# Whitening normalization, banded attention and routed feed-forward over image chunks

A Trainium2 kernel in raw Bass, and a series of changes to it. Each change is traced through the code, then its result is given.

The kernel first reads all image pairs through `x1`, where PE accumulates a Gram matrix and DVE column sums, and a preparation phase turns these into the whitening weights and posts `s_prep`. It then walks over `G` chunks in a software pipeline: step `g` of each engine works on chunk `g` and on the chunks up to six behind it, one for each stage, in loops of seven steps. PE writes the PSUM tensors `p01`, `p2`, `p34`, `p56` and `p7`, ACT and DVE read them out, and Pool does part of the elementwise work. A last phase reads the spilled chunks back and runs the feed-forward layers. The engines are ordered by semaphores, most of which count chunks during the walk, and the helper `wait` emits nothing for a static count of zero or less.

## The inputs

The reference program's inputs, by name, type and shape:

~~~text
x: float32 [16, 56, 56, 64]
L0_conv_gamma: float32 [1, 1, 1, 64]
L0_conv_beta: float32 [1, 1, 1, 64]
L1_attn_gamma: float32 [64]
L1_attn_beta: float32 [64]
L1_ffn_router_w: float32 [8, 64]
L1_ffn_w1: float32 [8, 64, 64]
L1_ffn_b1: float32 [8, 64]
L1_ffn_w2: float32 [8, 64, 64]
L1_ffn_b2: float32 [8, 64]
~~~

## The kernel

This version passes the check below. Parts that the changes do not touch are left out, as marked.

~~~python
import concourse.bass as bass
from concourse import mybir
from contextlib import ExitStack
H = 2
BLK = 64
NB = 7
CH = NB * BLK
C = 64
WIN = 16
KEYS = BLK + 2 * WIN
E = 8
PARTS = 3
CP = 32
M_GROUP = 16
ITERS = 5
EPS_W = 1e-5
EPS_LN = 1e-5
SLOT2 = [0, 1, 0, 1, 0, 1, 2]
SLOT3 = [0, 1, 2, 0, 1, 2, 3]
ROUTE_GEXP = 3
def hybrid_kernel(nc, x, g0, b0, g1, b1v, rw, w1, b1, w2, b2, k_eye, k_fold, k_group, k_block, k_band,
                  k_rank, k_sel, out):
    f32, bf16, f32r = mybir.dt.float32, mybir.dt.bfloat16, mybir.dt.float32r
    ALU, ACT, AX = mybir.AluOpType, mybir.ActivationFunctionType, mybir.AxisListType
    IMGS, HH, WW, _ = x.shape
    NP = IMGS // H
    TOK = HH * WW
    CPI = TOK // CH
    G = NP * CPI
    N = IMGS * TOK
    PTOK = H * TOK // 128
    assert CPI == 7 and G % 2 == 0 and PTOK * 128 == H * TOK
    SCALE = float(C) ** -0.5
# ... lines 34 to 37 left out
    spill = nc.dram_tensor("tn_spill", (G, 128, CH), f32).ap()
    ctx = ExitStack()
    with ctx:
        def sb(name, shape, dt=f32):
            return ctx.enter_context(nc.sbuf_tensor(name, shape, dt))
        def pb(name, shape):
            return ctx.enter_context(nc.psum_tensor(name, shape, f32))
        def sem(name):
            return ctx.enter_context(nc.semaphore(name))
# ... lines 47 to 65 left out
        ARENA = 9840
# ... lines 67 to 120 left out
        with nc.sbuf_tensor("yb", [128, 7, CH], f32) as yb:
# ... lines 122 to 162 left out
        def wait(eng, s, n):
            if not isinstance(n, int) or n > 0:
                eng.wait_ge(s, n)
        def walk(eng, step, period, chunks, skew):
            assert chunks % period == 0 and skew <= period
            for c in range(period):
                step(c, c, lambda d, c=c: d <= c)
            with eng.Fori(1, chunks // period) as i:
                for c in range(period):
                    step(i * period + c, c, lambda d: True)
            for c in range(skew):
                step(chunks + c, c, lambda d, c=c: d > c)
        def prv(c, d, n=7):
            return (c - d) % n
        def norms(has):
            lo = 0 if has(0) else 1 if has(3) else 2
            hi = 3 if has(4) else 2 if has(3) else 1
            return lo, hi
        def route_image(g, c):
            im = g // 7 - (1 if c == 6 else 2)
            return im if 0 <= im < NP and c != 5 else None
        blk = ctx.enter_context(nc.Block())
        @blk.sync
        def _(sp):
            sp.dma_start(x1[:, 0, :], x_pairs[0]).then_inc(s_x1[0], 16)
            sp.dma_start(x1[:, 1, :], x_pairs[1]).then_inc(s_x1[1], 16)
            for dst, src in ((eye[:, :], k_eye), (fold, k_fold), (group, k_group),
                             (block, k_block), (band[:, :], k_band),
                             (rank[:, :], k_rank.partition_broadcast(128)), (sel_f[:, :], k_sel),
                             (gam0, g0.rearrange("a b c d -> (a b c d)").partition_broadcast(64)),
                             (b2_f[:, H * C:], b0.rearrange("a b c d -> (a b c d)").partition_broadcast(128)),
                             (gam1[:, :], g1.partition_broadcast(128)),
                             (bet1[:, :], b1v.partition_broadcast(128))):
                sp.dma_start(dst, src).then_inc(s_const, 16)
            with sp.Fori(1, NP // 2) as i:
                for k in range(2):
                    n = i * 2
                    sp.wait_ge(s_gram, n + k - 1)
                    sp.wait_ge(s_colsum, n + k - 1)
                    sp.dma_start(x1[:, k, :], x_pairs[n + k]).then_inc(s_x1[k], 16)
            sp.wait_ge(s_gram, NP)
            sp.wait_ge(s_colsum, NP)
            def step(g, c, has):
                if has(0):
                    wait(sp, s_xt, g - 2)
                    for h in range(H):
                        sp.dma_start(x2[64 * h:64 * h + 64, SLOT3[c], :].rearrange("p (b c) -> p b c", b=NB),
                                     x_chunks[h, g]).then_inc(s_x2[c], 16)
            walk(sp, step, 7, G, 0)
            sp.wait_ge(s_xt, G)
            def step3(g, c, has):
                if has(0):
                    wait(sp, s_hi, g - 1)
                    wait(sp, s_lo, g - 1)
                    for d in range(2):
                        sp.dma_start(tdup[64 * d:64 * d + 64, c, :].rearrange("p (h n) -> p h n", h=H),
                                     spill[g].rearrange("(h p) n -> p h n", h=H)).then_inc(s_td[c], 16)
                if has(2):
                    wait(sp, s_fin, g - 1)
                    for h in range(H):
                        sp.dma_start(out_chunks[h, g - 2], fin[64 * h:64 * h + 64, c, :].rearrange("p (b c) -> p b c", b=NB))\
                          .then_inc(s_out[c], 16)
            for c in range(2):
                sp.wait_ge(s_sp[c], 16)
                step3(c, c, lambda d: d == 0)
            for k in range(3):
                spilled = sum(1 for c in range(7) if SLOT2[c] == k) * NP
                sp.wait_ge(s_sp[k], 16 * spilled)
            sp.wait_ge(s_s, G)
            with sp.Fori(1, G // 2) as i:
                for c in range(2):
                    step3(i * 2 + c, c, lambda d: True)
            for c in range(2):
                step3(G + c, c, lambda d: d > 0)
            for c in range(2):
                sp.wait_ge(s_out[c], 32 * (G // 2))
        @blk.gpsimd
        def _(pool):
# ... lines 241 to 251 left out
            v.memset(ones, 1.0)
            v.memset(v_s[:, :, :, :], 1.0).then_inc(s_zero, 1)
            pool.wait_ge(s_zero, 1)
            for h in range(H):
# ... lines 256 to 273 left out
            for p in range(PARTS):
# ... lines 275 to 278 left out
                pool.wait_ge(s_prep_pool, n)
            pool.wait_ge(s_prep, 1)
            for h in range(H):
                v.memset(qry[h], 0.0)
            v.memset(keys_t[:, 0, 0:WIN], 0.0)
            v.memset(keys_t[:, 6, WIN + CH:], 0.0).then_inc(s_zero, 1)
            def step(g, c, has):
                if has(5):
                    q, sl = g - 5, SLOT2[prv(c, 5)]
                    wait(pool, s_tn, q + 1)
                    v.tensor_tensor(resid[:, bass.ds(q * CH, CH)], t_s[:, sl].rearrange("p b c -> p (b c)"),
                                    tn_s[:, sl].rearrange("p b c -> p (b c)"), ALU.add).then_inc(s_res, 1)
                if has(2):
                    q = g - 2
                    wait(pool, s_p, q + 1)
                    pv = prob[:, :, :].rearrange("p h (b q) -> p (h b) q", b=NB)
                    v.tensor_tensor(pv, pv, band[:, :].unsqueeze(1).to_broadcast([KEYS, H * NB, BLK]),
                                    ALU.mult).then_inc(s_pm, 1)
                if has(3):
                    q, cq = g - 3, prv(c, 3)
                    sl = SLOT2[cq]
                    wait(pool, s_t, q + 1)
                    v.tensor_tensor(t_s[:, sl], t_s[:, sl], gam1[:, :].unsqueeze(1).to_broadcast([128, NB, C]),
                                    ALU.mult).then_inc(s_tp, 1)
                    wait(pool, s_tp, q + 1)
                    wait(pool, s_yb, q + 1)
                    v.tensor_tensor(t_s[:, sl], t_s[:, sl], yb[:, cq].rearrange("p (b c) -> p b c", b=NB),
                                    ALU.add).then_inc(s_t2, 1)
                if has(0):
                    wait(pool, s_xc, g + 1)
                    ybc = yb[:, c].rearrange("p (b c) -> p b c", b=NB)
                    v.tensor_tensor(ybc, ybc, bet1[:, :].unsqueeze(1).to_broadcast([128, NB, C]), ALU.add).then_inc(s_yb, 1)
            walk(pool, step, 7, G, 5)
            pool.wait_ge(s_s, G)
            v.memset(ct_s, 0.0)
            v.memset(cparts, 0.0).then_inc(s_zero, 1)
        @blk.scalar
        def _(act):
            a = nc.scalar
            a.preload_act_table_set("natural_log_exp_and_others")
            act.wait_ge(s_weights, 16 * (4 + H * (1 + PARTS)))
            a.activation(w1_hi[:, :], w1_f, ACT.Copy).then_inc(s_ca, 1)
            act.wait_ge(s_cd, 10)
            a.activation(small1[0:64, 3:4], small1[0:64, 0:1], ACT.Ln).then_inc(s_ca, 1)
            act.wait_ge(s_ca, 2)
            a.activation(small1[0:64, 4:5], small1[0:64, 3:4], ACT.Exp, scale=-0.5).then_inc(s_ca, 1)
            act.wait_ge(s_prep, 1)
            def step(g, c, has):
                if has(0):
                    wait(act, s_xt, g + 1)
                    wait(act, s_y, g)
                    a.activation(xt_s[:, :], p01[:, 0, 0:CH], ACT.Identity, bias=neg_mean[:, :]).then_inc(s_xts, 1)
                if has(6):
                    q, cq = g - 6, prv(c, 6)
                    wait(act, s_l, q + 1)
                    if cq == 0:
                        before = q // 7 - 1 if isinstance(q, int) else cur["period"] - 1
                        if not isinstance(before, int) or before >= 0:
                            wait(act, s_top, before * 17 + 1)
                    a.activation(logits[:, cq * NB:(cq + 1) * NB, :], p2[:, CH:CH + NB * E].rearrange("p (b e) -> p b e", b=NB),
                                 ACT.Copy).then_inc(s_ls, 1)
                if has(0):
                    wait(act, s_y, g + 1)
                    wait(act, s_t2, g - 6)
                    a.activation(yb[:, c, :], p01[:, 1, 0:CH], ACT.Copy).then_inc(s_ys, 1)
                if has(1):
                    q, cq = g - 1, prv(c, 1)
                    wait(act, s_xnt, q + 1)
                    wait(act, s_s, q - 1)
                    if isinstance(q, int) and q == 0:
                        act.wait_ge(s_zero, 2)
                    for h in range(H):
                        r = slice(64 * h, 64 * h + 64)
                        a.activation(qry[h][r, SLOT2[cq], :], p2[r, 0:CH], ACT.Copy)
                    if cq < 6:
                        a.activation(keys_t[:, cq + 1, 0:WIN], p2[:, CH - WIN:CH], ACT.Copy)
                    if cq > 0:
                        a.activation(keys_t[:, cq - 1, WIN + CH:], p2[:, 0:WIN], ACT.Copy)
                    a.activation(keys_t[:, cq, WIN:WIN + CH], p2[:, 0:CH], ACT.Copy).then_inc(s_xnts, 1)
                if has(3):
                    q = g - 3
                    wait(act, s_o, q + 1)
                    wait(act, s_w, g)
                    a.activation(sq[:, :, :], p7[:, 0:NB * (C + 1)].rearrange("p (b c) -> p b c", b=NB),
                                 ACT.Square).then_inc(s_sq, 1)
                if has(5):
                    q, sl = g - 5, SLOT2[prv(c, 5)]
                    wait(act, s_tnt, q + 1)
                    wait(act, s_l, q - 1)
                    if not isinstance(q, int) or q >= 2:
                        uses = sum(1 for k in range(prv(c, 5)) if SLOT2[k] == sl)
                        per = sum(1 for k in range(7) if SLOT2[k] == sl)
                        n = (q - prv(c, 5)) // 7 * per + uses if isinstance(q, int) else None
                        if n is None:
                            n = spill_count(q, prv(c, 5), per, uses)
                        wait(act, s_sp[sl], 16 * n)
                    a.activation(tnt_s[:, sl, :], p01[:, 0, 0:CH], ACT.Copy).then_inc(s_tnts, 1)
                    wait(act, s_tnts, q + 1)
                    act.dma_start(spill[q], tnt_s[:, sl, :]).then_inc(s_sp[sl], 16)
                if has(2):
                    q = g - 2
                    wait(act, s_vt, q + 1)
                    wait(act, s_o, q)
                    for k, (lo, n) in enumerate(((0, 4), (4, 3))):
                        last = a.activation(v_s[:, lo:lo + n, :, 0:C],
                                            p56[0:KEYS, k, 0:n * 128].rearrange("p (b h c) -> p b h c", b=n, h=H),
                                            ACT.Copy)
                    last.then_inc(s_vs, 1)
                im = image_routed(g, c)
                if c == ROUTE_GEXP and im is not None:
                    wait(act, s_gap, im + 1)
                    a.activation(top[:, 3, :], top[:, 2, :], ACT.Exp).then_inc(s_gexp, 1)
                lo, hi = norms(has)
                if lo < hi:
                    wait(act, s_w, g + 1)
                    a.activation(sm[:, 6, lo:hi, :], sm[:, 5, lo:hi, :], ACT.Ln).then_inc(s_ln, 1)
                    wait(act, s_ln, g + 1)
                    a.activation(sm[:, 7, lo:hi, :], sm[:, 6, lo:hi, :], ACT.Exp, scale=-0.5).then_inc(s_r, 1)
                if has(2):
                    q = g - 2
                    wait(act, s_s, q + 1)
                    a.activation(prob[:, :, :], p34[0:KEYS, :, 0:CH], ACT.Exp, scale=SCALE).then_inc(s_p, 1)
            cur = {}
            def spill_count(q, cq, per, uses):
                return cur["i"](cq) * per + uses
            def image_routed(g, c):
                return route_image(g, c) if isinstance(g, int) else cur["period"] - (1 if c == 6 else 2)
            def walk_act():
                for g in range(14):
                    step(g, g % 7, lambda d, g=g: d <= g)
                with act.Fori(2, G // 7) as i:
                    for c in range(7):
                        cur["i"] = lambda cq, c=c: i if cq <= c else i - 1
                        cur["period"] = i
                        step(i * 7 + c, c, lambda d: True)
                for c in range(7):
                    step(G + c, c, lambda d, c=c: d > c)
            walk_act()
            def gelu(g, c, j):
                u = g * 4 + j
                wait(act, s_h, u + 1)
                wait(act, s_gm, u - 1)
                a.activation(hid[:, j % 2, :].rearrange("p (h n) -> p h n", h=H),
                             (p34 if j % 2 == 0 else p56)[:, :, 0:CH], ACT.Gelu, bias=b1_s[:, j:j + 1]).then_inc(s_g, 1)
            def high(g, c):
                if isinstance(g, int) and g >= G:
                    return
                n = cur["round"](g)
                wait(act, s_td[c], 32 * n)
                wait(act, s_h, 4 * (g - 1))
                a.activation(thl[:, c], tdup[:, c].rearrange("p (h n) -> p h n", h=H), ACT.Copy).then_inc(s_hi, 1)
            def step3(g, c, has, i):
                if has(0):
                    gelu(g, c, 0)
                    gelu(g, c, 1)
                if has(1):
                    wait(act, s_l2, 4 * g)
                    wait(act, s_tt, g - 1)
                    a.activation(y3, p2[:, 0:CH], ACT.Copy).then_inc(s_y3s, 1)
                if has(0):
                    gelu(g, c, 2)
                    if not (isinstance(g, int) and g + 1 >= G):
                        cur["round"] = lambda _: (i + 1 if c == 0 else i + 2)
                        high(g + 1, 1 - c)
                    gelu(g, c, 3)
            cur["round"] = lambda _: 1
            high(0, 0)
            step3(0, 0, lambda d: d <= 0, 0)
            act.wait_ge(s_gap, NP)
            a.activation(top[:, 3, :], top[:, 2, :], ACT.Exp).then_inc(s_gexp, 1)
            step3(1, 1, lambda d: d <= 1, 0)
# ... lines 450 to 456 left out
        def _(dve):
            v = nc.vector
            n_cd = [0]
            def link(ins):
                n_cd[0] += 1
                ins.then_inc(s_cd, 1)
                dve.wait_ge(s_cd, n_cd[0])
            for k in range(2):
                dve.wait_ge(s_x1[k], 16)
                v.tensor_reduce(colsum[:, k, :], x1[:, k, :].rearrange("p (t c) -> p c t", c=C), AX.X, ALU.add).then_inc(s_colsum, 1)
            for n in range(2, NP):
                dve.wait_ge(s_x1[n % 2], 16 * (n // 2 + 1))
                v.tensor_reduce(colsum[:, n, :], x1[:, n % 2, :].rearrange("p (t c) -> p c t", c=C), AX.X, ALU.add).then_inc(s_colsum, 1)
            dve.wait_ge(s_colsum, NP)
            for k in range(2):
                last = v.tensor_reduce(colsum2[:, k, :], colsum.rearrange("p n c -> p c n"), AX.X, ALU.add)
            link(last)
            dve.wait_ge(s_gram, NP)
            link(v.tensor_copy(gram, p34[:, 0, 0:C]))
            dve.wait_ge(s_cp, 1)
# ... lines 477 to 507 left out
            dve.wait_ge(s_prep_pool, 3 * PARTS - 1)
            v.tensor_copy(white[64:128, 1, :], p2[64:128, 0:C]).then_inc(s_prep, 1)
            T = NB * CPI
            def route(im, k):
                if k == 12:
                    wait(dve, s_gexp, im + 1)
                else:
                    wait(dve, s_top, im * 17 + (k + 1 if k < 12 else k))
                val = pick[:, 2]
                r = 0 if k < 6 else 1
                def over_e(x):
                    return x.unsqueeze(2).to_broadcast([128, T, E])
# ... lines 520 to 544 left out
                if k == 17:
                    v.tensor_tensor(comb[:, bass.ds(im * (T * E), T * E)].rearrange("p (t e) -> p t e", e=E),
                                    pick[:, 0], pick[:, 1], ALU.add).then_inc(s_comb, 1)
                    return
                ins.then_inc(s_top, 1)
            def per_block(x):
                return x.unsqueeze(2).to_broadcast([128, NB, C])
            def step(g, c, has):
# ... lines 553 to 557 left out
                if has(0):
                    wait(dve, s_ys, g + 1)
                    for b in range(NB):
                        last = v.bn_stats(st[:, 0, b, :], ybc[:, b, :])
# ... lines 562 to 565 left out
                if lo < hi:
                    last.then_inc(s_v, 1)
                    wait(dve, s_v, g * 4 + 1)
                    v.tensor_tensor(sm[:, 0, two, :], st[:, ab, :, 1], st[:, ab, :, 4], ALU.add)
# ... lines 570 to 591 left out
                if lo < hi:
                    wait(dve, s_r, g + 1)
                    v.tensor_tensor(sm[:, 8, lo:hi, :], sm[:, 5, lo:hi, :], sm[:, 7, lo:hi, :], ALU.mult).then_inc(s_n, 1)
                    wait(dve, s_n, g * 3 + 1)
                    v.scalar_tensor_tensor(sm[:, 8, lo:hi, :], sm[:, 8, lo:hi, :], -0.5, sm[:, 7, lo:hi, :], ALU.mult, ALU.mult).then_inc(s_n, 1)
                    wait(dve, s_n, g * 3 + 2)
                    v.scalar_tensor_tensor(sm[:, 9, lo:hi, :], sm[:, 8, lo:hi, :], 1.5, sm[:, 7, lo:hi, :], ALU.add, ALU.mult).then_inc(s_n, 1)
                if has(0):
                    wait(dve, s_xnt, g)
# ... lines 601 to 619 left out
                if has(6) and prv(c, 6) == 6:
                    wait(dve, s_ls, g - 5)
                    v.tensor_copy(pick[:, 2], logits[:, :, :]).then_inc(s_top, 1)
            cur = {}
            def walk_dve():
                for g in range(14):
                    step(g, g % 7, lambda d, g=g: d <= g)
                with dve.Fori(2, G // 7) as i:
                    cur["period"] = i
                    for c in range(7):
                        step(i * 7 + c, c, lambda d: True)
                for c in range(7):
                    step(G + c, c, lambda d, c=c: d > c)
            walk_dve()
            def ct_copy(g, c):
                wait(dve, s_ct, g + 1)
                v.tensor_copy(ct_s[0:H * CP, c, :], p7[0:H * CP, 0:CH]).then_inc(s_cts, 1)
            def low(g, c):
                wait(dve, s_hi, g + 1)
                v.tensor_tensor(thl[64:128, c], tdup[64:128, c].rearrange("p (h n) -> p h n", h=H),
                                thl[64:128, c].bitcast(f32), ALU.subtract).then_inc(s_lo, 1)
# ... lines 641 to 656 left out
            def gate(g, c, j):
                u = g * 4 + j
                wait(dve, s_g, u + 1)
                wait(dve, s_c, u + 1)
                wait(dve, s_l2, u - 1)
                v.tensor_tensor(gated[:, j % 2, :].rearrange("p (h n) -> p h n", h=H),
                                hid[:, j % 2, :].rearrange("p (h n) -> p h n", h=H),
                                p01[:, :, 0:CH], ALU.mult).then_inc(s_gm, 1)
            def step3(g, c, has, more=True, routing=((), (), (), ())):
                if has(0):
# ... lines 667 to 682 left out
                elif has(1):
                    finish(g - 1, 1 - c)
            def finish(q, cq):
                wait(dve, s_tt, q + 1)
                stored(dve, q, cq)
                v.tensor_tensor(fin[:, cq, :], p7[:, 0:CH], resid[:, bass.ds(q * CH, CH)], ALU.add).then_inc(s_fin, 1)
            def stored(eng, q, cq):
                if isinstance(q, int):
                    wait(eng, s_out[cq], 32 * (q // 2))
                else:
                    wait(eng, s_out[cq], 32 * cur["fin"])
            low(0, 0)
            dve.wait_ge(s_comb, NP - 1)
            dve.wait_ge(s_zero, 3)
            for k in range(5):
                parts_step(0, 0, k)
            ct_copy(0, 0)
            for g in range(4):
                routing = {0: ((3, 4), (5, 6), (7, 8), (9, 10, 11)), 1: ((12, 13), (14, 15), (16,), (17,))}
                step3(g, g % 2, lambda d, g=g: d <= g, routing=routing.get(g, ((), (), (), ())))
            dve.wait_ge(s_comb, NP)
            with dve.Fori(2, G // 2 - 1) as i:
                cur["fin"] = i - 1
# ... lines 706 to 712 left out
        def _(pe):
            t = nc.tensor
            for n in range(NP):
                pe.wait_ge(s_x1[n % 2], 16 * (n // 2 + 1))
                for k in range(PTOK):
                    hh = (n * PTOK + k) % 2
                    tile = x1[:, n % 2, k * C:(k + 1) * C]
                    last = t.matmul(p34[64 * hh:64 * hh + 64, 0, 0:C], tile, tile,
                                    start=(n * PTOK + k < 2), stop=(n * PTOK + k >= NP * PTOK - 2))
                last.then_inc(s_gram, 1)
            pe.wait_ge(s_const, 16 * 11)
            pe.wait_ge(s_zero, 1)
            pe.wait_ge(s_cd, 2)
            t.matmul(p2[:, 0:C], ones, colsum2[:, 0, :], start=True, stop=True)
            t.matmul(p2[:, C:C + 1], colsum2.rearrange("p a b -> p (a b)"), ones[:, 0:1], start=True, stop=True)
            t.matmul(p2[:, 2 * C:3 * C], fold, gram, start=True, stop=True).then_inc(s_cp, 1)
            pe.wait_ge(s_cd, 9)
            t.matmul(p7[0:64, 0:1], group, small1[0:64, 1:2], start=True, stop=True).then_inc(s_cp, 1)
            for it in range(ITERS - 1):
                pe.wait_ge(s_cd, 14 + 2 * it)
                t.matmul(p2[0:64, 0:2 * C], psig[0:64, 0, :], psig[0:64].rearrange("p a b -> p (a b)"),
                         start=True, stop=True).then_inc(s_cp, 1)
                pe.wait_ge(s_cd, 15 + 2 * it)
                t.matmul(p7[0:64, 0:C], pq[0:64, 0, :], pq[0:64, 1, :], start=True, stop=True).then_inc(s_cp, 1)
            pe.wait_ge(s_cd, 14 + 2 * (ITERS - 1) + 5)
            t.matmul(p2[:, 0:C], fold[0:64, :], rmat[0:64], start=True, stop=True).then_inc(s_cp, 1)
            pe.wait_ge(s_prep, 1)
            def flip(dst, src, weights, width=BLK, blocks=range(NB)):
                for b in blocks:
                    for h in range(H):
                        last = t.matmul(dst[64 * h:64 * h + 64, b * width:(b + 1) * width], src[:, b * BLK:(b + 1) * BLK],
                                        weights[:, h * width:(h + 1) * width], start=True, stop=True)
                return last
            def to_paired(dst, src):
                for b in range(NB // 2):
                    t.transpose(dst[:, b * 128:(b + 1) * 128], src[:, b * 128:(b + 1) * 128], eye[:, :])
                return flip(dst, src, eye, blocks=[NB - 1])
            def from_paired(dst, src, weights, width, bias=None):
                def product(region, stationary, moving, m):
                    if bias is not None:
                        t.matmul(region, ones_h[:, 0:m], bias[:, 0:m], start=True, stop=False)
                    return t.matmul(region, stationary, moving, start=bias is None, stop=True)
                for b in range(NB // 2):
                    product(dst[:, b * 2 * width:(b + 1) * 2 * width], src[:, b * 128:(b + 1) * 128], weights, 128)
                for h in range(H):
                    last = product(dst[64 * h:64 * h + 64, (NB - 1) * width:NB * width], src[:, (NB - 1) * BLK:CH],
                                   weights[:, h * width:(h + 1) * width], 64)
                return last
            def step(g, c, has):
                if has(0):
                    pe.wait_ge(s_x2[c], 32 * (g // 7 + 1) if isinstance(g, int) else 32 * (cur["i"] + 1))
                    wait(pe, s_tnts, g - 5)
                    to_paired(p01[:, 0], x2[:, SLOT3[c], :]).then_inc(s_xt, 1)
                if has(6):
                    q, sl = g - 6, SLOT2[prv(c, 6)]
                    wait(pe, s_tnts, q + 1)
                    wait(pe, s_xnts, min(g - 1, G) if isinstance(g, int) else g - 1)
                    wait(pe, s_ls, q)
                    from_paired(p2[:, CH:], tnt_s[:, sl, :], router[:, :, :].rearrange("p h e -> p (h e)"), E).then_inc(s_l, 1)
                if has(0):
                    wait(pe, s_ys, g)
                    wait(pe, s_xts, g + 1)
                    from_paired(p01[:, 1], xt_s[:, :], white[:, :, :].rearrange("p h c -> p (h c)"), C,
                                bias=bet0_rows).then_inc(s_y, 1)
                if has(1):
                    q = g - 1
                    wait(pe, s_xn, q + 1)
                    wait(pe, s_xnts, q)
                    wait(pe, s_ls, g - 5)
                    flip(p2, xn_s[:, :, :].rearrange("p b c -> p (b c)"), eye).then_inc(s_xnt, 1)
                if has(3):
                    q = g - 3
                    wait(pe, s_pm, q + 1)
                    wait(pe, s_vs, q + 1)
                    wait(pe, s_t, q)
                    for b in range(NB):
                        for h in range(H):
                            last = t.matmul(p7[64 * h:64 * h + 64, b * (C + 1):(b + 1) * (C + 1)],
                                            prob[:, h, b * BLK:(b + 1) * BLK], v_s[:, b, h, :], start=True, stop=True)
                    last.then_inc(s_o, 1)
                if has(5):
                    q, sl = g - 5, SLOT2[prv(c, 5)]
                    wait(pe, s_tn, q + 1)
                    if has(0):
                        wait(pe, s_xts, g + 1)
                    else:
                        wait(pe, s_tnts, q)
                    to_paired(p01[:, 0], tn_s[:, sl].rearrange("p b c -> p (b c)")).then_inc(s_tnt, 1)
                if has(2):
                    q, cq = g - 2, prv(c, 2)
                    wait(pe, s_xnts, q + 2 if has(1) else q + 1)
                    wait(pe, s_vs, q)
                    for b in range(NB):
                        last = t.transpose(p56[0:KEYS, b // 4, (b % 4) * 128:(b % 4 + 1) * 128],
                                           keys_t[:, cq, b * BLK:b * BLK + KEYS], eye[:, :])
                    last.then_inc(s_vt, 1)
                    wait(pe, s_p, q)
                    for b in range(NB):
                        for lo, hi in ((0, BLK), (BLK, KEYS)):
                            for h in range(H):
                                last = t.matmul(p34[lo:hi, h, b * BLK:(b + 1) * BLK],
                                                keys_t[:, cq, b * BLK + lo:b * BLK + hi],
                                                qry[h][:, SLOT2[cq], b * BLK:(b + 1) * BLK], start=True, stop=True)
                    last.then_inc(s_s, 1)
            cur = {}
            for c in range(7):
                step(c, c, lambda d, c=c: d <= c)
            with pe.Fori(1, G // 7) as i:
                cur["i"] = i
                for c in range(7):
                    step(i * 7 + c, c, lambda d: True)
            for c in range(7):
                step(G + c, c, lambda d, c=c: d > c)
            pe.wait_ge(s_p, G)
            pe.wait_ge(s_vs, G)
            pe.wait_ge(s_t, G)
            pe.wait_ge(s_ls, G)
            pe.wait_ge(s_xnts, G)
            def comb_t(g, c):
                wait(pe, s_cpt, g + 1)
                wait(pe, s_fin, g - 1)
                for b in range(NB // 2):
                    t.matmul(p7[0:H * CP, b * 128:(b + 1) * 128], cparts[:, c, 2 * b * CP:2 * (b + 1) * CP], eye_h[:, :],
                             start=True, stop=True)
                for h in range(H):
                    last = t.matmul(p7[CP * h:CP * h + CP, (NB - 1) * BLK:CH], cparts[:, c, (NB - 1) * CP:NB * CP],
                                    eye_h[:, 64 * h:64 * h + 64], start=True, stop=True)
                last.then_inc(s_ct, 1)
            def first_layer(g, c, j):
                u = g * 4 + j
                bank = p34 if j % 2 == 0 else p56
                if j == 0:
                    wait(pe, s_lo, g + 1)
                wait(pe, s_g, u - 1)
                for k, w in enumerate((w1_hi, w1_lo)):
                    for h in range(H):
                        last = t.matmul(bank[:, h, 0:CH], w[:, 128 * j:128 * (j + 1)], thl[:, c, h, :],
                                        start=(k == 0), stop=(k == 1))
                last.then_inc(s_h, 1)
            def spread(g, c, j):
                u = g * 4 + j
                if j == 0:
                    wait(pe, s_cts, g + 1)
                wait(pe, s_gm, u)
                for h in range(H):
                    last = t.matmul(p01[:, h, 0:CH], selector[:, (4 * h + j) * 128:(4 * h + j + 1) * 128],
                                    ct_s[:, c, :], start=True, stop=True)
                last.then_inc(s_c, 1)
            def second_layer(g, c, j):
                u = g * 4 + j
# ... lines 863 to 869 left out
                for h in range(H):
                    last = t.matmul(p2[64 * h:64 * h + 64, 0:CH], w2_s[:, j, :], gated[:, j % 2, h * CH:(h + 1) * CH],
                                    start=False, stop=(j == 3))
                last.then_inc(s_l2, 1)
            def back(g, more):
                wait(pe, s_y3s, g + 1)
                wait(pe, s_cts, g + 2 if more else g + 1)
                wait(pe, s_fin, g)
                to_paired(p7, y3).then_inc(s_tt, 1)
# ... lines 879 to 903 left out
_INS = ['x', 'L0_conv_gamma', 'L0_conv_beta', 'L1_attn_gamma', 'L1_attn_beta', 'L1_ffn_router_w', 'L1_ffn_w1',
        'L1_ffn_b1', 'L1_ffn_w2', 'L1_ffn_b2']
def _constants(n_tokens):
# ... lines 907 to 910 left out
    block = np.tile(grp * f((1.0 - EPS_W) / (n_tokens - 1.0)), (2, 1))
# ... lines 912 to 918 left out
    return {"eye": np.eye(128, dtype=f), "fold": np.tile(eye64, (2, 2)), "group": grp, "block": block,
            "band": band, "rank": np.arange(E, 0, -1).astype(f), "sel": sel.reshape(128, -1)}
def kernel(**inputs):
# ... lines 922 to 930 left out
    for name, a in named.items():
        a = _np.ascontiguousarray(a)
        arrays[f"in_{name}_dram"] = a
        args.append(nc.dram_tensor(f"in_{name}_dram", a.shape, _mybir.dt.from_np(a.dtype), kind="ExternalInput").ap())
    args.append(nc.dram_tensor("out_0_dram", shape, _mybir.dt.float32, kind="ExternalOutput").ap())
# ... lines 936 to 939 left out
~~~

## The check

Each version is built for the chip and then run in the instruction-level simulator with its race detector on. The run must end, and the outputs must be finite and agree with the reference within bounds. A version can fail by a data race (a PSUM bank conflict among them), a semaphore race, a deadlock, NaN or inf, wrong values, a read of memory that it has not written, or a refusal by the build. The simulator fills memory that was never written with NaN and refuses most reads of bytes that still belong to an earlier tile.

## Change 1, to the kernel above

~~~diff
--- before.py
+++ after.py
@@ -200,8 +200,7 @@
                     sp.wait_ge(s_gram, n + k - 1)
                     sp.wait_ge(s_colsum, n + k - 1)
                     sp.dma_start(x1[:, k, :], x_pairs[n + k]).then_inc(s_x1[k], 16)
-            sp.wait_ge(s_gram, NP)
-            sp.wait_ge(s_colsum, NP)
+            sp.wait_ge(s_prep, 1)
             def step(g, c, has):
                 if has(0):
                     wait(sp, s_xt, g - 2)
@@ -375,15 +374,6 @@
                     a.activation(tnt_s[:, sl, :], p01[:, 0, 0:CH], ACT.Copy).then_inc(s_tnts, 1)
                     wait(act, s_tnts, q + 1)
                     act.dma_start(spill[q], tnt_s[:, sl, :]).then_inc(s_sp[sl], 16)
-                if has(2):
-                    q = g - 2
-                    wait(act, s_vt, q + 1)
-                    wait(act, s_o, q)
-                    for k, (lo, n) in enumerate(((0, 4), (4, 3))):
-                        last = a.activation(v_s[:, lo:lo + n, :, 0:C],
-                                            p56[0:KEYS, k, 0:n * 128].rearrange("p (b h c) -> p b h c", b=n, h=H),
-                                            ACT.Copy)
-                    last.then_inc(s_vs, 1)
                 im = image_routed(g, c)
                 if c == ROUTE_GEXP and im is not None:
                     wait(act, s_gap, im + 1)
@@ -396,6 +386,13 @@
                     a.activation(sm[:, 7, lo:hi, :], sm[:, 6, lo:hi, :], ACT.Exp, scale=-0.5).then_inc(s_r, 1)
                 if has(2):
                     q = g - 2
+                    wait(act, s_vt, q + 1)
+                    wait(act, s_o, q)
+                    for k, (lo, n) in enumerate(((0, 4), (4, 3))):
+                        last = a.activation(v_s[:, lo:lo + n, :, 0:C],
+                                            p56[0:KEYS, k, 0:n * 128].rearrange("p (b h c) -> p b h c", b=n, h=H),
+                                            ACT.Copy)
+                    last.then_inc(s_vs, 1)
                     wait(act, s_s, q + 1)
                     a.activation(prob[:, :, :], p34[0:KEYS, :, 0:CH], ACT.Exp, scale=SCALE).then_inc(s_p, 1)
             cur = {}
@@ -814,6 +811,14 @@
                                                 keys_t[:, cq, b * BLK + lo:b * BLK + hi],
                                                 qry[h][:, SLOT2[cq], b * BLK:(b + 1) * BLK], start=True, stop=True)
                     last.then_inc(s_s, 1)
+                if has(6):
+                    q, sl = g - 6, SLOT2[prv(c, 6)]
+                    wait(pe, s_tnts, q + 1)
+                    if has(0):
+                        wait(pe, s_ys, g + 1)
+                    else:
+                        wait(pe, s_ls, q)
+                    from_paired(p01[:, 1], tnt_s[:, sl, :], router[:, :, :].rearrange("p h e -> p (h e)"), E).then_inc(s_l, 1)
             cur = {}
             for c in range(7):
                 step(c, c, lambda d, c=c: d <= c)
~~~

The change makes the sync queue wait for `s_prep` before the `x2` loads, moves ACT's `v_s` copies down beside the `prob` exponential, and adds a router product into `p01[:, 1]` at the end of the PE step. Two things are to be checked: whether `s_l` at `q + 1` still certifies the product that ACT reads from `p2`, and whether `s_prep` certifies every earlier read of `x1`.

In PE's step `g`, with `q = g - 6`, `from_paired(p2[:, CH:], ...)` increments `s_l`, and the added `from_paired(p01[:, 1], ...)` at the end of the step increments it again. After step 6 the count is 2, although only chunk 0 has been multiplied. ACT's step 7 has `q = 1`, so `wait(act, s_l, q + 1)` asks for 2 and passes. PE's step 7 meanwhile passes `s_tnts` at 2, `s_xnts` at 6 and `s_ls` at 1, all posted in ACT's step 6, and writes chunk 1's product into `p2[:, CH:]`. The newest PE post that ACT has waited for is `s_xt` at 8, ahead of that product. ACT's `logits` copy and PE's write therefore share the bank of `p2` unordered, the collision that the PSUM page of the Trainium skill describes.

`s_prep` is incremented by DVE's copy into `white[64:128, 1, :]`, behind `dve.wait_ge(s_colsum, NP)` and `dve.wait_ge(s_gram, NP)`. These count the reductions and the Gram matmuls that read `x1`, so this place holds and `p2` decides.

Verdict: it fails with a data race.

Result: the version failed with a data race.

~~~text
PsumBankConflict: PSUM bank conflict (core 0): Activation READ(p2) and the earlier PE WRITE(p2) both use PSUM bank 2, partitions 0-31, and nothing orders them: the earlier instruction is PE instruction #853 and engine Activation is only synchronized with PE instructions through #850. Two engines may not access one 2048-byte PSUM bank within the same 32-partition quadrant at the same time, reads included and whether or not their bytes overlap (here partitions 0-127 on PE and 0-127 on Activation): the bank is one single-ported RAM per partition and the hardware does not arbitrate. On trn2 the NEFF runs to completion and NRT reports TRAINIUM_NC_ERROR_TYPE_PSUM_COLLISION (NRT_EXEC_COMPLETED_WITH_ERR, code 1004), a colliding read can return corrupted data and a colliding Activation or DVE write is mostly dropped; measured for every pairing of a PE write, an Activation read or write and a DVE read or write in one block, clean across quadrants and across banks. Order the two with a semaphore wait, or put them on different banks. (neuron-cc's scheduler fences such pairs, in a pass concourse does not run; Tile serializes the accesses to each PSUM bank.)
[cut]
~~~

## Change 2, to the kernel above

~~~diff
--- before.py
+++ after.py
@@ -200,8 +200,7 @@
                     sp.wait_ge(s_gram, n + k - 1)
                     sp.wait_ge(s_colsum, n + k - 1)
                     sp.dma_start(x1[:, k, :], x_pairs[n + k]).then_inc(s_x1[k], 16)
-            sp.wait_ge(s_gram, NP)
-            sp.wait_ge(s_colsum, NP)
+            sp.wait_ge(s_prep, 1)
             def step(g, c, has):
                 if has(0):
                     wait(sp, s_xt, g - 2)
@@ -375,15 +374,6 @@
                     a.activation(tnt_s[:, sl, :], p01[:, 0, 0:CH], ACT.Copy).then_inc(s_tnts, 1)
                     wait(act, s_tnts, q + 1)
                     act.dma_start(spill[q], tnt_s[:, sl, :]).then_inc(s_sp[sl], 16)
-                if has(2):
-                    q = g - 2
-                    wait(act, s_vt, q + 1)
-                    wait(act, s_o, q)
-                    for k, (lo, n) in enumerate(((0, 4), (4, 3))):
-                        last = a.activation(v_s[:, lo:lo + n, :, 0:C],
-                                            p56[0:KEYS, k, 0:n * 128].rearrange("p (b h c) -> p b h c", b=n, h=H),
-                                            ACT.Copy)
-                    last.then_inc(s_vs, 1)
                 im = image_routed(g, c)
                 if c == ROUTE_GEXP and im is not None:
                     wait(act, s_gap, im + 1)
@@ -396,6 +386,13 @@
                     a.activation(sm[:, 7, lo:hi, :], sm[:, 6, lo:hi, :], ACT.Exp, scale=-0.5).then_inc(s_r, 1)
                 if has(2):
                     q = g - 2
+                    wait(act, s_vt, q + 1)
+                    wait(act, s_o, q)
+                    for k, (lo, n) in enumerate(((0, 4), (4, 3))):
+                        last = a.activation(v_s[:, lo:lo + n, :, 0:C],
+                                            p56[0:KEYS, k, 0:n * 128].rearrange("p (b h c) -> p b h c", b=n, h=H),
+                                            ACT.Copy)
+                    last.then_inc(s_vs, 1)
                     wait(act, s_s, q + 1)
                     a.activation(prob[:, :, :], p34[0:KEYS, :, 0:CH], ACT.Exp, scale=SCALE).then_inc(s_p, 1)
             cur = {}
~~~

The change replaces the sync queue's waits on `s_gram` and `s_colsum` by one on `s_prep`, and moves ACT's `v_s` copies below the norm activations. Two things are to be checked: whether `s_prep` at 1 implies that all reads of `x1` have ended, and whether ACT's wait on `s_w` at `g + 1` can be met before ACT posts `s_vs` for chunk `g - 2`.

`x1` is read by PE's Gram matmuls, whose last one for each pair increments `s_gram`, and by DVE's `tensor_reduce` calls, which increment `s_colsum`. DVE's stream has `dve.wait_ge(s_colsum, NP)` and `dve.wait_ge(s_gram, NP)` ahead of the copy into `white[64:128, 1, :]` that increments `s_prep`. Matmuls complete in program order, so `s_prep` at 1 contains both removed conditions. The eleven constant loads and all `x1` loads stand earlier on the sync queue, so the new wait holds back nothing that the preparation needs.

ACT's step `g` now brings `s_vs` to `g - 1` behind its wait on `s_w` at `g + 1`. The printed waits on `s_vs` are PE's, and in step `g` they ask for `g - 2`. The count `g - 1` is first asked for in step `g + 1`, right behind `wait(pe, s_pm, q + 1)` at the same count. Pool posts that behind `s_p` at `g - 1`, which ACT posted behind the same `s_w` wait before the move too. No new edge arises, and `p56` is rewritten only behind `s_vs` at `g - 1`.

Verdict: it passes the check.

Result: the version passed the check.

## Change 3, to the kernel above

~~~diff
--- before.py
+++ after.py
@@ -766,7 +766,6 @@
                 if has(6):
                     q, sl = g - 6, SLOT2[prv(c, 6)]
                     wait(pe, s_tnts, q + 1)
-                    wait(pe, s_xnts, min(g - 1, G) if isinstance(g, int) else g - 1)
                     wait(pe, s_ls, q)
                     from_paired(p2[:, CH:], tnt_s[:, sl, :], router[:, :, :].rearrange("p h e -> p (h e)"), E).then_inc(s_l, 1)
                 if has(0):
~~~

The change removes PE's wait on `s_xnts` ahead of the router product into `p2[:, CH:]`. Two things are to be checked: whether `s_tnts` at `q + 1` implies that ACT's copies out of `p2[:, 0:CH]` for chunk `g - 2` have finished, and whether the same order holds in the steps after `G`, where the removed wait was capped by `min`.

`s_tnts` at `q + 1`, which is `g - 5`, is posted by ACT's copy into `tnt_s` in step `g - 1`. In that ACT step the `has(1)` block, which copies chunk `g - 2` out of `p2[:, 0:CH]` and posts `s_xnts` at `g - 1`, is issued earlier. PE also holds the completion directly: in its own step `g - 1`, the `has(2)` block has `q = g - 3` and executes `wait(pe, s_xnts, q + 2 if has(1) else q + 1)`, which asks for `g - 1`. PE's step `g` comes after that wait, so the copies have ended before the router product starts. ACT's earlier read of `p2[:, CH:]` is still covered by `wait(pe, s_ls, q)`.

The removed wait asked for `G - 1` in step `G` and for `G` afterwards. Step `G - 1` waits for `(G - 3) + 2`, which is `G - 1`. Step `G` still has both blocks and waits for `(G - 2) + 2`, which is `G`, the final count. Every later router product stands behind that wait, so the drain keeps the same order.

Verdict: it passes the check.

Result: the version passed the check.

## Change 4, on top of change 2

~~~diff
--- before.py
+++ after.py
@@ -327,16 +327,6 @@
                     wait(act, s_xt, g + 1)
                     wait(act, s_y, g)
                     a.activation(xt_s[:, :], p01[:, 0, 0:CH], ACT.Identity, bias=neg_mean[:, :]).then_inc(s_xts, 1)
-                if has(6):
-                    q, cq = g - 6, prv(c, 6)
-                    wait(act, s_l, q + 1)
-                    if cq == 0:
-                        before = q // 7 - 1 if isinstance(q, int) else cur["period"] - 1
-                        if not isinstance(before, int) or before >= 0:
-                            wait(act, s_top, before * 17 + 1)
-                    a.activation(logits[:, cq * NB:(cq + 1) * NB, :], p2[:, CH:CH + NB * E].rearrange("p (b e) -> p b e", b=NB),
-                                 ACT.Copy).then_inc(s_ls, 1)
-                if has(0):
                     wait(act, s_y, g + 1)
                     wait(act, s_t2, g - 6)
                     a.activation(yb[:, c, :], p01[:, 1, 0:CH], ACT.Copy).then_inc(s_ys, 1)
@@ -395,6 +385,15 @@
                     last.then_inc(s_vs, 1)
                     wait(act, s_s, q + 1)
                     a.activation(prob[:, :, :], p34[0:KEYS, :, 0:CH], ACT.Exp, scale=SCALE).then_inc(s_p, 1)
+                if has(6):
+                    q, cq = g - 6, prv(c, 6)
+                    wait(act, s_l, q + 1)
+                    if cq == 0:
+                        before = q // 7 - 1 if isinstance(q, int) else cur["period"] - 1
+                        if not isinstance(before, int) or before >= 0:
+                            wait(act, s_top, before * 17 + 1)
+                    a.activation(logits[:, cq * NB:(cq + 1) * NB, :], p01[:, 1, 0:NB * E].rearrange("p (b e) -> p b e", b=NB),
+                                 ACT.Copy).then_inc(s_ls, 1)
             cur = {}
             def spill_count(q, cq, per, uses):
                 return cur["i"](cq) * per + uses
@@ -760,14 +759,7 @@
                     pe.wait_ge(s_x2[c], 32 * (g // 7 + 1) if isinstance(g, int) else 32 * (cur["i"] + 1))
                     wait(pe, s_tnts, g - 5)
                     to_paired(p01[:, 0], x2[:, SLOT3[c], :]).then_inc(s_xt, 1)
-                if has(6):
-                    q, sl = g - 6, SLOT2[prv(c, 6)]
-                    wait(pe, s_tnts, q + 1)
-                    wait(pe, s_xnts, min(g - 1, G) if isinstance(g, int) else g - 1)
-                    wait(pe, s_ls, q)
-                    from_paired(p2[:, CH:], tnt_s[:, sl, :], router[:, :, :].rearrange("p h e -> p (h e)"), E).then_inc(s_l, 1)
-                if has(0):
-                    wait(pe, s_ys, g)
+                    wait(pe, s_ls, g - 6)
                     wait(pe, s_xts, g + 1)
                     from_paired(p01[:, 1], xt_s[:, :], white[:, :, :].rearrange("p h c -> p (h c)"), C,
                                 bias=bet0_rows).then_inc(s_y, 1)
@@ -775,7 +767,6 @@
                     q = g - 1
                     wait(pe, s_xn, q + 1)
                     wait(pe, s_xnts, q)
-                    wait(pe, s_ls, g - 5)
                     flip(p2, xn_s[:, :, :].rearrange("p b c -> p (b c)"), eye).then_inc(s_xnt, 1)
                 if has(3):
                     q = g - 3
@@ -811,6 +802,14 @@
                                                 keys_t[:, cq, b * BLK + lo:b * BLK + hi],
                                                 qry[h][:, SLOT2[cq], b * BLK:(b + 1) * BLK], start=True, stop=True)
                     last.then_inc(s_s, 1)
+                if has(6):
+                    q, sl = g - 6, SLOT2[prv(c, 6)]
+                    wait(pe, s_tnts, q + 1)
+                    if has(0):
+                        wait(pe, s_ys, g + 1)
+                    else:
+                        wait(pe, s_ls, q)
+                    from_paired(p01[:, 1], tnt_s[:, sl, :], router[:, :, :].rearrange("p h e -> p (h e)"), E).then_inc(s_l, 1)
             cur = {}
             for c in range(7):
                 step(c, c, lambda d, c=c: d <= c)
~~~

The change moves the router product to the end of the PE step and into `p01[:, 1]`, moves ACT's `logits` copy to match, and adjusts the waits. Two things are to be checked: whether every write of `p01[:, 1]` follows ACT's last read of it, including steps where `s_ls` at `g - 6` is not yet positive, and whether the new order leaves PE, ACT and DVE without a circular wait.

PE writes `p01[:, 1]` twice in step `g`: the `white` product and, at the end, the router product. ACT reads the first into `yb` (`s_ys` at `g + 1`) and the second into `logits` (`s_ls` at `g - 5`). The router product waits for `s_ys` at `g + 1`, or in the drain for `s_ls` at `q`; the next `white` product waits for `s_ls` at `g - 5`. For `g` from 1 to 6, `wait(pe, s_ls, g - 6)` emits nothing. There `wait(pe, s_xts, g + 1)` orders the write: ACT posts it behind the previous step's `yb` copy, and the Trainium skill's PSUM page calls ScalarE's queue strict FIFO.

Before its tail, PE's step `g` asks for `s_tnts` at `g - 5`, `s_ls` at `g - 6`, `s_vs` and `s_p` at `g - 2`, all from ACT's step `g - 1`, and for `s_xts` at `g + 1` and `s_xnts` at `g`, which ACT posts before its own tail. ACT's tail needs `s_s` and `s_l` from PE's step `g`. DVE's wait on `s_ls` stands behind its `wait(dve, s_r, g + 1)`, already past `s_w`. No wait points forward. The `flip` no longer needs `s_ls`, since in the walk ACT now reads `p2` only in the copies that `s_xnts` counts.

Verdict: it passes the check.

Result: the version passed the check.

## Change 5, on top of change 2

~~~diff
--- before.py
+++ after.py
@@ -775,7 +775,6 @@
                     q = g - 1
                     wait(pe, s_xn, q + 1)
                     wait(pe, s_xnts, q)
-                    wait(pe, s_ls, g - 5)
                     flip(p2, xn_s[:, :, :].rearrange("p b c -> p (b c)"), eye).then_inc(s_xnt, 1)
                 if has(3):
                     q = g - 3
~~~

The change removes PE's wait on `s_ls` at `g - 5` ahead of the `flip` into `p2`. Two things are to be checked: whether the remaining waits on `s_xn` and `s_xnts` put the `flip` behind ACT's `logits` copy out of `p2[:, CH:]`, and whether no PE write touches the bank of `p2` while ACT reads any columns of it.

In step `g` PE writes chunk `g - 6`'s router product into `p2[:, CH:]` and posts `s_l` at `g - 5`; ACT's step `g` then copies those columns into `logits`. Take `g = 6`. The `flip` now waits for `s_xn` at 6 and `s_xnts` at 5. ACT posts the latter in step 5. The former speaks of chunk 5, whose `yb` copy also belongs to ACT's step 5, and DVE's printed wait on `s_ls` needs `has(6) and prv(c, 6) == 6`, first true at `g = 12`. Neither count lies behind the `logits` copy of step 6.

Between the product and the `flip`, PE also waits for `s_ys` at 6, from ACT's step 5, and for `s_xts` at 7, posted by the `xt_s` copy that ACT issues just ahead of the `logits` copy. PE can therefore write `p2[:, 0:CH]` while ACT reads from column 448 on. The columns are disjoint, but 448 + 64 fp32 columns make one 2 KiB bank, and by the Trainium skill's PSUM page a PE write and a ScalarE read in one bank and quadrant collide whichever bytes they touch.

Verdict: it fails with a data race.

Result: the version failed with a data race.

~~~text
PsumBankConflict: PSUM bank conflict (core 0): PE WRITE(p2) and the earlier Activation READ(p2) both use PSUM bank 2, partitions 0-31, and nothing orders them: the earlier instruction is Activation instruction #70 and engine PE is only synchronized with Activation instructions through #69. Two engines may not access one 2048-byte PSUM bank within the same 32-partition quadrant at the same time, reads included and whether or not their bytes overlap (here partitions 0-127 on Activation and 0-63 on PE): the bank is one single-ported RAM per partition and the hardware does not arbitrate. On trn2 the NEFF runs to completion and NRT reports TRAINIUM_NC_ERROR_TYPE_PSUM_COLLISION (NRT_EXEC_COMPLETED_WITH_ERR, code 1004), a colliding read can return corrupted data and a colliding Activation or DVE write is mostly dropped; measured for every pairing of a PE write, an Activation read or write and a DVE read or write in one block, clean across quadrants and across banks. Order the two with a semaphore wait, or put them on different banks. (neuron-cc's scheduler fences such pairs, in a pass concourse does not run; Tile serializes the accesses to each PSUM bank.)
[cut]
~~~

## Change 6, to the kernel above

~~~diff
--- before.py
+++ after.py
@@ -396,6 +396,13 @@
                     a.activation(sm[:, 7, lo:hi, :], sm[:, 6, lo:hi, :], ACT.Exp, scale=-0.5).then_inc(s_r, 1)
                 if has(2):
                     q = g - 2
+                    wait(act, s_vt, q + 1)
+                    wait(act, s_o, q)
+                    for k, (lo, n) in enumerate(((0, 4), (4, 3))):
+                        last = a.activation(v_s[:, lo:lo + n, :, 0:C],
+                                            p56[0:KEYS, k, 0:n * 128].rearrange("p (b h c) -> p b h c", b=n, h=H),
+                                            ACT.Copy)
+                    last.then_inc(s_vs, 1)
                     wait(act, s_s, q + 1)
                     a.activation(prob[:, :, :], p34[0:KEYS, :, 0:CH], ACT.Exp, scale=SCALE).then_inc(s_p, 1)
             cur = {}
~~~

The change adds a second set of `v_s` copies from `p56`, with its own increment of `s_vs`, ahead of the `prob` exponential, and keeps the first set. Two things are to be checked: whether `s_vs` at a given count still certifies the chunk that each PE wait means, and whether the second set's accesses to `p56` and `v_s` are ordered against PE's transposes and products.

ACT's step `g` now increments `s_vs` twice for chunk `g - 2`, so it ends at `2 * (g - 1)`. PE's `wait(pe, s_vs, q + 1)` with `q = g - 3` asks for `g - 2`; at `g = 8` that is 6, reached after ACT's step 4 and chunk 2, while PE means chunk 5. The line above it, `wait(pe, s_pm, q + 1)`, carries the order instead. Pool posts `s_pm` at `g - 2` behind `s_p` at `g - 2`, which ACT posts in step `g - 1` with the `prob` exponential, behind both sets of copies of chunk `g - 3` on ScalarE's strict FIFO queue. PE's product therefore reads a finished `v_s`.

The second set rereads an unchanged `p56` and writes the same values. Its `wait(act, s_o, q)` with `q = g - 2` lies past PE's product of chunk `g - 3`, the previous reader of `v_s`. PE next reads `v_s` and rewrites `p56` in step `g + 1`, both behind `s_pm` at `g - 1`, hence behind `s_p` at `g - 1` and both sets. After the walk, `pe.wait_ge(s_p, G)` covers the last chunk.

Verdict: it passes the check.

Result: the version passed the check.
